# A change to a kernel

A Trainium2 kernel in raw Bass. Each change is traced through the code before it is run; then its result is given, and at the end why.

## The inputs

From the reference program:

~~~python
kernel_name = 'mk_seq_postln_d1_jaxref_r8_c8509b'
_drawn_inputs = setup_inputs
def setup_inputs(seed: int=0):
    np.random.seed(seed)
    _w = jnp.asarray
    def _L0_attn_setup():
        import jax, jax.numpy as jnp
        import numpy as np
        B, T, D, H = (2, 256, 128, 16)
        HD = D // H
        key = jax.random.key(seed)
        ks = jax.random.split(key, 9)
        w = lambda k, shp: jax.random.normal(k, shp, jnp.float32) * 0.02
        return {'x': jax.random.normal(ks[0], (B, T, D), jnp.float32), 'Wq': w(ks[1], (D, D)), 'bq': jnp.zeros((D,), jnp.float32), 'Wk': w(ks[2], (D, D)), 'bk': jnp.zeros((D,), jnp.float32), 'Wv': w(ks[3], (D, D)), 'bv': jnp.zeros((D,), jnp.float32), 'Wo': w(ks[4], (D, D)), 'bo': jnp.zeros((D,), jnp.float32), 'Wqs': w(ks[5], (3, HD)), 'bqs': jnp.zeros((3,), jnp.float32), 'Wks': w(ks[6], (3, HD)), 'bks': jnp.zeros((3,), jnp.float32), 'Wvs': w(ks[7], (3, HD)), 'bvs': jnp.zeros((3,), jnp.float32), 'temp': jnp.float32(1.0)}
    _L0_attn_in = _L0_attn_setup()
    def _L0_ffn_setup():
        import jax, jax.numpy as jnp
        import numpy as np
        HIDDEN = 128
        INTER = 512
        key = jax.random.key(seed)
        k1, k2, k3, k4, k5 = jax.random.split(key, 5)
        hidden_states = jax.random.normal(k1, (4, 256, HIDDEN), dtype=jnp.float32)
        W1 = jax.random.normal(k2, (HIDDEN, INTER), dtype=jnp.float32) * (1.0 / np.sqrt(HIDDEN))
        b1 = jax.random.normal(k3, (INTER,), dtype=jnp.float32) * 0.02
        W2 = jax.random.normal(k4, (INTER, HIDDEN), dtype=jnp.float32) * (1.0 / np.sqrt(INTER))
        b2 = jax.random.normal(k5, (HIDDEN,), dtype=jnp.float32) * 0.02
        return {'hidden_states': hidden_states, 'W1': W1, 'b1': b1, 'W2': W2, 'b2': b2}
    _L0_ffn_in = _L0_ffn_setup()
    _d = {'L0_attn_x': _L0_attn_in['x'], 'L0_attn_Wq': _L0_attn_in['Wq'], 'L0_attn_bq': _L0_attn_in['bq'], 'L0_attn_Wk': _L0_attn_in['Wk'], 'L0_attn_bk': _L0_attn_in['bk'], 'L0_attn_Wv': _L0_attn_in['Wv'], 'L0_attn_bv': _L0_attn_in['bv'], 'L0_attn_Wo': _L0_attn_in['Wo'], 'L0_attn_bo': _L0_attn_in['bo'], 'L0_attn_Wqs': _L0_attn_in['Wqs'], 'L0_attn_bqs': _L0_attn_in['bqs'], 'L0_attn_Wks': _L0_attn_in['Wks'], 'L0_attn_bks': _L0_attn_in['bks'], 'L0_attn_Wvs': _L0_attn_in['Wvs'], 'L0_attn_bvs': _L0_attn_in['bvs'], 'L0_attn_temp': _L0_attn_in['temp'], 'L0_ffn_W1': _L0_ffn_in['W1'], 'L0_ffn_b1': _L0_ffn_in['b1'], 'L0_ffn_W2': _L0_ffn_in['W2'], 'L0_ffn_b2': _L0_ffn_in['b2']}
    _x0 = _d['L0_attn_x']
    _d['L0_attn_x'] = jax.random.normal(jax.random.fold_in(jax.random.key(seed), 1), (4, 1024, 128), dtype=_x0.dtype)
    del _x0
    return _d
def setup_inputs(seed=0):
    import zlib
    import numpy as np
    out = dict(_drawn_inputs(seed))
    spreads = {'L0_attn_bq': (0.0, 0.8),
     'L0_attn_bk': (0.0, 0.8),
     'L0_attn_bv': (0.0, 0.387),
     'L0_attn_bo': (0.0, 0.1),
     'L0_attn_bqs': (0.0, 0.8),
     'L0_attn_bks': (0.0, 0.8),
     'L0_attn_bvs': (0.0, 0.8)}
    factors = {'L0_attn_Wq': 8.0,
     'L0_attn_Wk': 8.0,
     'L0_attn_Wv': 8.0,
     'L0_attn_Wqs': 8.0,
     'L0_attn_Wks': 8.0,
     'L0_attn_Wvs': 8.0,
     'L0_ffn_b1': 5.084,
     'L0_ffn_b2': 3.42}
    for name, (base, spread) in spreads.items():
        noise = np.random.default_rng([zlib.crc32(name.encode()), seed]).standard_normal(out[name].shape)
        drawn = base * np.exp(spread * noise) if base else spread * noise
        out[name] = jnp.asarray(drawn.astype(out[name].dtype))
    for name, factor in factors.items():
        out[name] = (out[name] * factor).astype(out[name].dtype)
    return out
~~~

## The kernel

This version passes the check below. Parts that the changes do not touch are left out, as marked.

~~~python
from contextlib import ExitStack
import numpy as np
import concourse.bass as bass
from concourse import mybir
F32 = mybir.dt.float32
BF16 = mybir.dt.bfloat16
ACT = mybir.ActivationFunctionType
ALU = mybir.AluOpType
AX_X = mybir.AxisListType.X
BATCH, TOK, D, H = 4, 1024, 128, 16
HD = D // H
INTER = 512
P = 128
HALF = TOK // 2
TILES = TOK // P
HT = HALF // P
GROUPS = 4
GH = H // GROUPS
UNITS = 2 * GROUPS
FC = INTER // P
KM = 6 * HD
KB = KM + 3
KS = KB + 3
WARMING = 16
C3 = 3 * H
CR = 64 + C3
VW = 32
EPS = 1e-5
ROWJ = ("max_rows", "norm", "wo", "ffn2", "v", "bd")
TWO_ONES = float(np.array([0x3F803F80], np.uint32).view(np.float32)[0])
SCORE_RING, ROW_RING = 3, 2
_W = {}
_at = 0
for _name, _width in (
    ("ident", P), ("wqT", P), ("wkT", P), ("wk", P), ("wv", P), ("selAC", CR), ("selBD", CR), ("cols", 16),
    ("wvT", P), ("wqs", P), ("bqs", H), ("bv_row", P), ("woT", P), ("bo_row", P), ("b2_row", P),
    ("w1", INTER), ("w2", INTER)):
    _W[_name] = (_at, _width)
    _at += _width
W_COLS = _at
W_FIRST = _W["wvT"][0]
COL = {"bq": 0, "bk": 1, "bv": 2, "bksAC": 3, "bvsBD": 4, "temp": 5, "sign": 6, "b1": 7}
COUNTS = {
    "weights": {"score": 1},
    "x_load": {"x": 16},
    "xT": {"score": 1},
    "ac": {"score": 1},
    "bd": {"row": 1},
    "q": {"score": 1},
    "k": {"score": 1},
    "kbias": {"score": 1},
    "v": {"row": 1},
    "split": {"split": 1, "pool_step": 3},
    "split_first": {"split": 1, "dve_step": 3},
    "store_kb": {"kb_stored": 16},
    "stage_v": {"staged": 1},
    "max_split": {"max_split": 1, "dve_step": 3},
    "max_rows": {"row": 1, "max_stored": 16},
    "resid": {"resid": 16, "resid_bo": 1},
    "norm": {"row": 1, "dve_step": 1},
    "warm": {},
    "oT": {"score": 1},
    "wo": {"row": 1},
    "stats1": {"dve_step": 1, "ln_stats": 1, "pool_step": 2, "ln1": 1, "x1_b2": 1},
    "x1T": {"score": 1},
    "ffn1": {"score": 1},
    "ffn2": {"row": 1},
    "stats2": {"dve_step": 1, "ln_stats": 1, "pool_step": 2, "out": 1, "out_stored": 16},
}
NAMES = ("score", "row", "pv", "saved", "x", "split", "stored0", "stored1", "stored2", "stored3", "kb_stored", "loaded0", "loaded1", "loaded2", "loaded3",
         "staged", "max_split", "max_stored", "shift0", "shift1", "resid", "resid_bo", "ln_stats", "ln1", "x1_b2", "out",
         "out_stored", "dve_step", "pool_step")
LOAD_DMAS, LOAD_KB_DMAS, SHIFT_DMAS, STORE_DMAS = 4, 2, 2, 6
LEAD = 12
def counts_of(job):
    kind, i = job[0], job[1]
    if kind == "store":
        return {f"stored{i}": 16 * STORE_DMAS}
    if kind == "load":
        return {f"loaded{i % GROUPS}": 16 * LOAD_DMAS}
    if kind == "load_kb":
        return {f"loaded{i % GROUPS}": 16 * LOAD_KB_DMAS}
    if kind == "max_rows":
        return COUNTS[kind] | {f"shift{i % 2}": 16 * SHIFT_DMAS}
    return COUNTS[kind]
def tail_jobs(half):
    jobs = {(0, 0): [("resid", half)], (0, 6): [("oT", half)], (0, 7): [("wo", half)], (1, 0): [("stats1", half)],
            (1, 3): [("x1T", half)], (3, 0): [("ffn2", half)], (3, 1): [("stats2", half)]}
    for t in range(HT):
        jobs[(0, t)] = jobs.get((0, t), []) + [("norm", (half, t))]
    for c, at in enumerate(((1, 4), (1, 5), (2, 4), (2, 5))):
        jobs[at] = [("ffn1", (half, c))]
    return jobs
PROJECT = {(0, 0): [("x_load", 0)], (0, 4): [("xT", 0)], (0, 5): [("xT", 1)], (1, 1): [("q", 0)], (1, 2): [("q", 1)],
           (1, 3): [("split", 0)], (1, 6): [("ac", 0)], (1, 7): [("bd", 0)], (2, 1): [("ac", 1)], (2, 2): [("bd", 1)],
           (2, 3): [("k", 0)], (2, 6): [("k", 1)], (2, 7): [("split", 1), ("kbias", 0)], (3, 4): [("kbias", 1)],
           (3, 5): [("split", 2)], (3, 6): [("v", 0)],
           (4, 6): [("store", 0), ("store_kb", 0)], (4, 7): [("store", 1)], (5, 2): [("store", 2)], (5, 3): [("store", 3)]}
PROJECT_FIRST = [("xT", 0), ("xT", 1), ("q", 0), ("q", 1), ("split_first", (0, None)), ("ac", 0), ("ac", 1), ("bd", 0),
                 ("bd", 1), ("k", 0), ("k", 1), ("kbias", 0), ("kbias", 1), ("split_first", (1, 0)),
                 ("split_first", (1, 1)), ("split_first", (2, None)), ("store", 0), ("store_kb", 0), ("load", 0),
                 ("load_kb", 0), ("store", 1), ("load", 1), ("load_kb", 1), ("store", 2), ("load", 2), ("load_kb", 2),
                 ("store", 3), ("load", 3), ("load_kb", 3), ("v", 0), ("stage_v", 0), ("stage_v", 1), ("stage_v", 2),
                 ("stage_v", 3)]
class Step:
    def __init__(self, exp=None, maxima=(), pv=None, finished=None, jobs=()):
        self.exp, self.maxima, self.pv, self.finished, self.jobs = exp, list(maxima), pv, finished, list(jobs)
def max_tiles(step):
    return [(step // TILES, n // GH, n % GH) for n in (2 * (step % TILES), 2 * (step % TILES) + 1)]
def batch_steps(project_next, tail_before):
    steps = []
    for u in range(UNITS):
        for s in range(TILES):
            jobs = []
            if s == 4 and (u + 1 < UNITS or project_next):
                jobs.append(("max_split", u + 1))
            if s == 5 and (u + 1 < UNITS or project_next):
                jobs.append(("max_rows", u + 1))
            if tail_before and (u, s) == (0, 1):
                jobs += [("load", -1), ("load_kb", -1), ("stage_v", -1)]
            if tail_before:
                jobs += tail_jobs(1).get((u, s), [])
            jobs += tail_jobs(0).get((u - GROUPS, s), [])
            if project_next:
                jobs += PROJECT.get((u, s), [])
                if u > GROUPS and s == 1:
                    jobs += [("load", u - GROUPS - 1), ("load_kb", u - GROUPS - 1), ("stage_v", u - GROUPS - 1)]
            ahead = u * TILES + s + LEAD
            maxima = max_tiles(ahead) if ahead < UNITS * TILES or project_next else []
            any_before = tail_before or (u, s) != (0, 0)
            pv = divmod(u * TILES + s - 1, TILES) if any_before else None
            steps.append(Step((u, s), maxima, pv, u - 1 if s == 0 and any_before else None, jobs))
    if not project_next:
        steps.append(Step(None, [], (UNITS - 1, TILES - 1), UNITS - 1))
    return steps
def opening_steps():
    steps = [Step(jobs=[("weights", 0), ("x_load", 0)] + PROJECT_FIRST)]
    for step in range(LEAD):
        chain = [("max_split", 0), ("max_rows", 0)] if step == TILES else []
        steps.append(Step(maxima=max_tiles(step), jobs=chain))
    steps[-1].jobs.append(("warm", 0))
    return steps
def closing_steps():
    return [Step(jobs=j) for _, j in sorted(tail_jobs(1).items())]
class Segment:
    def __init__(self, steps):
        self.steps = steps
        self.total = dict.fromkeys(NAMES, 0)
        self.number = {}
        for n, step in enumerate(steps):
            if step.exp:
                for hh in range(GH):
                    self._count("score", ("exp", step.exp, hh))
            for tile in step.maxima:
                self._count("row", ("max", tile))
            if step.pv:
                self._count("pv", step.pv)
            if step.finished is not None:
                self._count("saved", step.finished)
            for job in step.jobs:
                for name, by in counts_of(job).items():
                    self._count(name, job, by)
    def _count(self, name, key, by=1):
        self.total[name] += by
        self.number[name, key] = self.total[name]
    def after(self, name, key):
        return self.base[name] + self.number.get((name, key), 0)
def build(nc, x, w, out):
    opening = Segment(opening_steps())
    first = Segment(batch_steps(True, False))
    middle = Segment(batch_steps(True, True))
    last = Segment(batch_steps(False, True))
    closing = Segment(closing_steps())
    loops = BATCH - 2
    def start_of(segment, i=0):
        before = {opening: [], first: [opening], middle: [opening, first], last: [opening, first] + [middle] * loops,
                  closing: [opening, first] + [middle] * loops + [last]}[segment]
        base = {n: sum(s.total[n] for s in before) for n in NAMES}
        if segment is middle:
            base = {n: i * middle.total[n] + base[n] if middle.total[n] else base[n] for n in NAMES}
        segment.base = base
        segment.opening, segment.closing = segment is opening, segment is closing
        segment.batch = {opening: -1, first: 0, middle: i + 1, last: BATCH - 1, closing: BATCH}[segment]
    def program(eng, emit):
        for segment in (opening, first):
            start_of(segment)
            emit(segment)
        with eng.Fori(0, loops) as i:
            start_of(middle, i)
            emit(middle)
        for segment in (last, closing):
            start_of(segment)
            emit(segment)
    def wait(eng, sem, count):
        if not isinstance(count, int) or count > 0:
            eng.wait_ge(sem, count)
    def last_of_group(i):
        return (GROUPS + i if i >= 0 else -1, TILES - 1)
    def alone(eng):
        eng.nop(nofuse=True)
    with ExitStack() as ctx:
        def sb(name, shape, dt):
            return ctx.enter_context(nc.sbuf_tensor(name, shape, dt))
        wt = sb("wt", [P, W_COLS], F32)
# ... lines 205 to 242 left out
        row_bank = [ctx.enter_context(nc.psum_tensor(f"row_bank{i}", [P, TOK], F32)) for i in range(ROW_RING)]
        score_bank = [ctx.enter_context(nc.psum_tensor(f"score_bank{i}", [P, HALF], F32)) for i in range(SCORE_RING)]
        pv_bank = ctx.enter_context(nc.psum_tensor("pv_bank", [P, HALF], F32))
        stacked = [nc.dram_tensor(f"stacked_{n}", (P, 6, TOK), BF16, kind="Internal").ap() for n in "qk"]
        stacked_kb = nc.dram_tensor("stacked_kb", (H, 3, TOK), BF16, kind="Internal").ap()
        stacked_max = nc.dram_tensor("stacked_max", (2, GH * 3 * HT, P), BF16, kind="Internal").ap()
        S = {n: ctx.enter_context(nc.semaphore(n)) for n in
# ... lines 250 to 253 left out
              "shift1_loaded", "resid_loaded", "resid_biased", "ln_stats", "rstd_ready", "ln1_done", "x1_biased", "out_ready", "out_stored",
              "dve_step", "pool_step")}
        group_stored = [S[f"group{g}_stored"] for g in range(GROUPS)]
        group_loaded = [S[f"group{g}_loaded"] for g in range(GROUPS)]
        shift_loaded = [S["shift0_loaded"], S["shift1_loaded"]]
        def W(name, a=0, n=None, rows=slice(0, P)):
            at, width = _W[name]
            return wt[rows, at + a:at + (width if n is None else a + n)]
        def col(name, i=0, rows=slice(0, P)):
            return W("cols", COL[name] + i, 1, rows)
        def half_of(t, h):
            return t[:, h * HALF:(h + 1) * HALF]
        def by_tile(bank):
            return bank.rearrange("p (t d) -> p t d", d=D)
        def head_rows(hh):
            return 64 * (hh % 2), hh // 2
        block = ctx.enter_context(nc.Block())
        @block.tensor
        def _(pe):
            def emit(seg):
                def score_slot(key):
                    n = seg.number["score", key] - 1
                    wait(pe, S["score_read"], seg.base["score"] + max(n - SCORE_RING + 1, 0))
                    return score_bank[n % SCORE_RING]
                def row_slot(key):
                    n = seg.number["row", key] - 1
                    wait(pe, S["row_read"], seg.base["row"] + max(n - ROW_RING + 1, 0))
                    return row_bank[n % ROW_RING]
                def scores(u, c, hh):
                    r, pair = head_rows(hh)
                    qh, g = divmod(u, GROUPS)
                    bank = score_slot(("exp", (u, c), hh))
                    rows = slice(r, r + KS)
                    nc.tensor.matmul(bank[:], k_op[rows, 2 * g + pair, c * P:(c + 1) * P],
                                     q_op[rows, 2 * g + pair, qh * HALF:(qh + 1) * HALF],
                                     start=True, stop=True).then_inc(S["score_filled"], 1)
                def max_pass(tiles):
                    for tile in tiles:
                        unit, t, hh = tile
                        r, pair = head_rows(hh)
                        qh, g = divmod(unit % UNITS, GROUPS)
                        if t == 0 and hh == 0:
                            wait(pe, group_loaded[g], seg.after(f"loaded{g}", ("load_kb", g)) if unit >= UNITS
                                 or unit < 2 else seg.after(f"loaded{g}", ("load_kb", g - GROUPS)))
                        bank = row_slot(("max", tile))
                        q0 = qh * HALF + t * P
                        for kh in range(2):
                            mm = nc.tensor.matmul(half_of(bank, kh), q_op[r:r + KB, 2 * g + pair, q0:q0 + P],
                                                  half_of(k_op[r:r + KB, 2 * g + pair], kh), start=True, stop=True)
                            if kh:
                                mm.then_inc(S["row_filled"], 1)
                            yield
                def values(u, c):
                    g = u % GROUPS
                    wait(pe, S["score_read"], seg.after("score", ("exp", (u, c), GH - 1)))
                    if c == 0:
                        wait(pe, S["attn_saved"], seg.after("saved", u - 1))
                        if u < GROUPS:
                            wait(pe, S["values_staged"], seg.after("staged", ("stage_v", u - GROUPS)))
                    for hh in range(GH):
                        mm = nc.tensor.matmul(pv_bank[VW * hh:VW * (hh + 1), :], v_cur[:, c, GH * g + hh, :],
                                              probs[:, c % 2, hh, :], start=(c == 0), stop=(c == TILES - 1))
                    mm.then_inc(S["pv_done"], 1)
                def job(kind, i):
                    if kind == "weights":
                        pe.wait_ge(S["w_first"], 16)
                        bank = score_slot((kind, i))
                        for n, (a, s, b) in enumerate((("wk", "selAC", "bk"), ("wv", "selBD", "bv"))):
                            nc.tensor.matmul(bank[:, n * CR:(n + 1) * CR], W(a), W(s), start=True, stop=True)
                            mm = nc.tensor.matmul(bank[0:CR, 2 * CR + n:2 * CR + n + 1], W(s), col(b),
                                                  start=True, stop=True)
                        mm.then_inc(S["score_filled"], 1)
                    elif kind == "xT":
                        wait(pe, S["x_loaded"], seg.after("x", ("x_load", 0)))
                        bank = score_slot((kind, i))
                        for t in range(HT):
                            mm = nc.tensor.transpose(bank[:, t * P:(t + 1) * P], x_in[:, HT * i + t, :], W("ident"))
                        mm.then_inc(S["score_filled"], 1)
                    elif kind in ("q", "ac"):
                        wait(pe, S["score_read"], seg.after("score", ("xT", i)))
                        if kind == "ac" and seg.opening:
                            pe.wait_ge(S["score_read"], seg.after("score", ("weights", 0)))
                        bank = score_slot((kind, i))
                        lhs, rows = (W("wqT"), P) if kind == "q" else (w_ac[:, 0:CR], CR)
                        nc.tensor.matmul(bank[0:rows, :], lhs, half_of(xT, i), start=True,
                                         stop=True).then_inc(S["score_filled"], 1)
                    elif kind == "bd":
                        bank = row_slot((kind, i))
                        nc.tensor.matmul(bank[0:CR, 0:HALF], w_ac[:, CR:2 * CR], half_of(xT, i), start=True,
                                         stop=True).then_inc(S["row_filled"], 1)
                    elif kind == "k":
                        wait(pe, S["row_read"], seg.after("row", ("bd", i)))
                        if seg.opening and i == 0:
                            pe.wait_ge(S["prepared"], 5)
                        bank = score_slot((kind, i))
                        nc.tensor.matmul(bank[:], W("wkT"), half_of(xT, i), start=True, stop=False)
                        nc.tensor.matmul(bank[:], wqs_s[0:CR, :], half_of(cross[0:CR], i), start=False,
                                         stop=True).then_inc(S["score_filled"], 1)
                    elif kind == "kbias":
                        bank = score_slot((kind, i))
                        nc.tensor.matmul(bank[0:H, :], bqs_s[0:CR, :], half_of(cross[0:CR], i), start=True,
                                         stop=True).then_inc(S["score_filled"], 1)
                    elif kind == "v":
                        if seg.opening:
                            pe.wait_ge(S["w_rest"], 16)
                        bank = by_tile(row_slot((kind, i))[:])
                        for t in range(TILES):
                            mm = nc.tensor.matmul(bank[:, t, :], xT[:, t * P:(t + 1) * P], W("wvT"),
                                                  start=True, stop=True)
                        mm.then_inc(S["row_filled"], 1)
                    elif kind == "max_rows":
                        wait(pe, S["max_split"], seg.after("max_split", ("max_split", i)))
                        bank = row_slot((kind, i))[:].bitcast(BF16)
                        alone(pe)
                        nc.tensor.transpose(bank[0:GH * 3 * HT, 0:P], max_parts[:].rearrange("p h r t -> p (h r t)"),
                                            ident_b[:]).then_inc(S["row_filled"], 1)
                    elif kind == "norm":
                        half, t = i
                        wait(pe, S["attn_saved"], seg.after("saved", GROUPS - 1 if half == 0 else -1))
                        bank = by_tile(row_slot((kind, i))[:])
                        for g in range(GROUPS):
                            mm = nc.tensor.transpose(bank[:, g, :], attn[:, half, g, t * P:(t + 1) * P], W("ident"))
                        mm.then_inc(S["row_filled"], 1)
                    elif kind == "warm":
                        for _ in range(WARMING):
                            nc.tensor.matmul(pv_bank[:], ident_b[:], half_of(parts[0][:, 0, :], 0),
                                             start=True, stop=True)
                    elif kind == "oT":
                        wait(pe, S["row_read"], seg.after("row", ("norm", (i, HT - 1))))
                        bank = score_slot((kind, i))
                        for t in range(HT):
                            mm = nc.tensor.transpose(bank[:, t * P:(t + 1) * P], o_tok[:, t, :], W("ident"))
                        mm.then_inc(S["score_filled"], 1)
                    elif kind == "wo":
                        wait(pe, S["score_read"], seg.after("score", ("oT", i)))
                        bank = by_tile(row_slot((kind, i))[:])
                        for t in range(HT):
                            mm = nc.tensor.matmul(bank[:, t, :], oT[:, t * P:(t + 1) * P], W("woT"),
                                                  start=True, stop=True)
                        mm.then_inc(S["row_filled"], 1)
                    elif kind == "x1T":
                        wait(pe, S["ln1_done"], seg.after("ln1", ("stats1", i)))
                        bank = score_slot((kind, i))
                        for t in range(HT):
                            mm = nc.tensor.transpose(bank[:, t * P:(t + 1) * P], x1[:, t, :], W("ident"))
                        mm.then_inc(S["score_filled"], 1)
                    elif kind == "ffn1":
                        half, c = i
                        wait(pe, S["score_read"], seg.after("score", ("x1T", half)))
                        bank = score_slot((kind, i))
                        nc.tensor.matmul(bank[:], W("w1", c * P, P), x1T[:], start=True,
                                         stop=True).then_inc(S["score_filled"], 1)
                    elif kind == "ffn2":
                        wait(pe, S["score_read"], seg.after("score", ("ffn1", (i, FC - 1))))
                        bank = by_tile(row_slot((kind, i))[:])
                        for t in range(HT):
                            for c in range(FC):
                                mm = nc.tensor.matmul(bank[:, t, :], hid[:, c, t * P:(t + 1) * P], W("w2", c * P, P),
                                                      start=(c == 0), stop=(c == FC - 1))
                        mm.then_inc(S["row_filled"], 1)
                for step in seg.steps:
                    rows = max_pass(step.maxima)
                    if step.exp:
                        u, c = step.exp
                        if c == 0:
                            key = ("max_rows", u)
                            wait(pe, shift_loaded[u % 2], seg.after(f"shift{u % 2}", key))
                        for hh in range(GH):
                            if hh == GH - 1 and not step.maxima and step.pv:
                                values(*step.pv)
                            scores(u, c, hh)
                            next(rows, None)
                    for _ in rows:
                        pass
                    for kind, i in step.jobs:
                        if kind == "max_rows":
                            job(kind, i)
                    if step.pv and (step.maxima or not step.exp):
                        values(*step.pv)
                    for kind, i in step.jobs:
                        if not (kind == "max_rows"):
                            job(kind, i)
            program(pe, emit)
        @block.scalar
        def _(act):
            def emit(seg):
                def filled(key):
                    n = seg.number["score", key] - 1
                    wait(act, S["score_filled"], seg.base["score"] + n + 1)
                    return score_bank[n % SCORE_RING]
                def job(kind, i):
                    if kind == "weights":
                        bank = filled((kind, i))
                        nc.scalar.activation(w_ac[:], bank[:, 0:2 * CR], ACT.Identity)
                        nc.scalar.activation(b_ac[0:CR, 0:1], bank[0:CR, 2 * CR:2 * CR + 1], ACT.Identity,
                                             bias=col("bksAC", rows=slice(0, CR)))
                        nc.scalar.activation(b_ac[0:CR, 1:2], bank[0:CR, 2 * CR + 1:2 * CR + 2], ACT.Identity,
                                             bias=col("bvsBD", rows=slice(0, CR))).then_inc(S["score_read"], 1)
                    elif kind == "xT":
                        bank = filled((kind, i))
                        nc.scalar.activation(half_of(xT, i), bank[:], ACT.Identity).then_inc(S["score_read"], 1)
                    elif kind == "ac":
                        bank = filled((kind, i))
                        if seg.opening and i == 0:
                            act.wait_ge(S["score_read"], seg.after("score", ("weights", 0)))
                        nc.scalar.activation(half_of(k3v[0:CR], i), bank[0:CR, :], ACT.Identity,
                                             bias=b_ac[0:CR, 0:1]).then_inc(S["score_read"], 1)
                    elif kind in ("q", "k", "kbias"):
                        bank = filled((kind, i))
                        which = ("q", "k", "kbias").index(kind)
                        if i == 0:
                            wait(act, S["parts_split"], seg.base["split"])
                        if kind == "q":
                            if seg.opening and i == 0:
                                act.wait_ge(S["prepared"], 1)
                            nc.scalar.activation(half_of(val[0], i), bank[:], ACT.Identity, scale=col("temp"),
                                                 bias=bq_t[:]).then_inc(S["score_read"], 1)
                        elif kind == "k":
                            nc.scalar.activation(half_of(val[1], i), bank[:], ACT.Identity,
                                                 bias=col("bk")).then_inc(S["score_read"], 1)
                        else:
                            nc.scalar.activation(half_of(val[2][0:H], i), bank[0:H, :],
                                                 ACT.Identity).then_inc(S["score_read"], 1)
                    elif kind == "oT":
                        bank = filled((kind, i))
                        nc.scalar.activation(oT[:], bank[:], ACT.Identity).then_inc(S["score_read"], 1)
                    elif kind == "x1T":
                        bank = filled((kind, i))
                        nc.scalar.activation(x1T[:], bank[:], ACT.Identity).then_inc(S["score_read"], 1)
                    elif kind == "ffn1":
                        bank = filled((kind, i))
                        nc.scalar.activation(hid[:, i[1], :], bank[:], ACT.Relu,
                                             bias=col("b1", i[1])).then_inc(S["score_read"], 1)
                for step in seg.steps:
                    if step.exp:
                        u, c = step.exp
                        wait(act, S["pv_done"], seg.after("pv", divmod(TILES * u + c - 2, TILES)))
                        for hh in range(GH):
                            bank = filled(("exp", (u, c), hh))
                            nc.scalar.activation(probs[:, c % 2, hh, :], bank[:], ACT.Exp).then_inc(S["score_read"], 1)
                    if step.finished is not None:
                        wait(act, S["pv_done"], seg.after("pv", step.pv))
                        qh, g = divmod(step.finished % UNITS, GROUPS)
                        nc.scalar.activation(attn[:, qh, g, :], pv_bank[:], ACT.Identity).then_inc(S["attn_saved"], 1)
                    for kind, i in step.jobs:
                        job(kind, i)
            act.wait_ge(S["w_first"], 16)
            program(act, emit)
        @block.vector
        def _(dve):
            done = [0]
            def emit(seg):
                done[0] = 0
                def then(ins):
                    done[0] += 1
                    ins.then_inc(S["dve_step"], 1)
                    dve.wait_ge(S["dve_step"], seg.base["dve_step"] + done[0])
                def filled(key):
                    n = seg.number["row", key] - 1
                    wait(dve, S["row_filled"], seg.base["row"] + n + 1)
                    return row_bank[n % ROW_RING]
                def statistics(tiles):
                    for t in tiles:
                        last = nc.vector.bn_stats(stats[:, t, :], pre_ln[:, t, :])
                    return last
                def mean_and_variance(to, done_sem):
                    then(statistics(range(HT // 2, HT)))
                    alone(dve)
                    for t in range(HT):
                        last = nc.vector.bn_aggr(mean_var[:, t, :], stats[:, t, :])
                    last.then_inc(S["ln_stats"], 1)
                    if seg.closing:
                        dve.wait_ge(S["rstd_ready"], 1 if to is x1 else 2)
                        if to is y:
                            dve.wait_ge(S["out_stored"], seg.base["out_stored"])
                        for t in range(HT):
                            last = nc.vector.tensor_scalar(to[:, t, :], pre_ln[:, t, :], mean_var[:, t, 0:1],
                                                           rstd[:, t:t + 1], ALU.subtract, ALU.mult)
                        last.then_inc(done_sem, 1)
                def job(kind, i):
                    if kind == "bd":
                        bank = filled((kind, i))
                        dve.wait_ge(S["score_read"], seg.after("score", ("ac", i)))
                        nc.vector.scalar_tensor_tensor(out=half_of(cross[0:CR], i), in0=bank[0:CR, 0:HALF],
                                                       scalar=b_ac[0:CR, 1:2], in1=half_of(k3v[0:CR], i),
                                                       op0=ALU.add, op1=ALU.mult).then_inc(S["row_read"], 1)
                    elif kind == "split_first":
                        which, half = i
                        rows, name = ((P, "q"), (P, "k"), (H, "kbias"))[which]
                        cols = slice(0, TOK) if half is None else slice(HALF * half, HALF * (half + 1))
                        v, part, r = val[which][0:rows, cols], parts[which][0:rows, :, cols], rest[0:rows, cols]
                        dve.wait_ge(S["score_read"], seg.after("score", (name, 1 if half is None else half)))
                        wait(dve, S["parts_split"], seg.after("split", (kind, i)) - 1)
                        then(nc.vector.tensor_copy(part[:, 0, :], v))
                        then(nc.vector.tensor_tensor(r, v, part[:, 0, :], ALU.subtract))
                        then(nc.vector.tensor_copy(part[:, 1, :], r))
                        nc.vector.tensor_tensor(part[:, 2, :], r, part[:, 1, :],
                                                ALU.subtract).then_inc(S["parts_split"], 1)
                    elif kind == "v":
                        bank = filled((kind, i))
                        wait(dve, S["values_staged"], seg.after("staged", ("stage_v", -1)))
                        bv = W("bv_row").unsqueeze(1).broadcast_to([P, TILES, D])
                        nc.vector.tensor_tensor(v_next[:], by_tile(bank[:]), bv, ALU.add).then_inc(S["row_read"], 1)
                    elif kind == "max_split":
                        buf = i % 2
                        tile = ("max", (i, HT - 1, GH - 1))
                        dve.wait_ge(S["row_read"], seg.after("row", tile))
                        nm, r = neg_max[:, buf], max_rest
                        then(nc.vector.tensor_copy(max_parts[:, :, 0, :], nm))
                        then(nc.vector.tensor_tensor(r[:, 0], nm, max_parts[:, :, 0, :], ALU.subtract))
                        then(nc.vector.tensor_copy(max_parts[:, :, 1, :], r[:, 0]))
                        nc.vector.tensor_tensor(max_parts[:, :, 2, :], r[:, 0], max_parts[:, :, 1, :],
                                                ALU.subtract).then_inc(S["max_split"], 1)
                    elif kind == "max_rows":
                        bank = filled((kind, i))
                        wait(dve, S["max_stored"], seg.after("max_stored", (kind, i)) - 16)
                        nc.vector.tensor_copy(max_row[:], bank[:].bitcast(BF16)[0:GH * 3 * HT, 0:P])\
                            .then_inc(S["row_read"], 1)
                    elif kind == "norm":
                        bank = filled((kind, i))
                        heads = bank[:, 0:GROUPS * P].rearrange("p (h r) -> p h r", r=VW)
                        then(nc.vector.reciprocal(recip[:, i[1], :], heads[:, :, HD]))
                        nc.vector.tensor_tensor(o_tok[:, i[1], :].rearrange("p (h d) -> p h d", d=HD),
                                                heads[:, :, 0:HD], recip[:, i[1], :].unsqueeze(2).broadcast_to([P, H, HD]),
                                                ALU.mult).then_inc(S["row_read"], 1)
                    elif kind == "wo":
                        bank = filled((kind, i))
                        wait(dve, S["resid_biased"], seg.after("resid_bo", ("resid", i)))
                        wait(dve, S["out_ready"], seg.after("out", ("stats2", i)) - 1)
                        b = by_tile(bank[:, 0:HALF])
                        nc.vector.tensor_tensor(pre_ln[:], b, resid_bo[:], ALU.add).then_inc(S["row_read"], 1)
                        dve.wait_ge(S["row_read"], seg.after("row", (kind, i)))
                        statistics(range(HT // 2))
                    elif kind == "ffn2":
                        bank = filled((kind, i))
                        wait(dve, S["x1_biased"], seg.after("x1_b2", ("stats1", i)))
                        b = by_tile(bank[:, 0:HALF])
                        nc.vector.tensor_tensor(pre_ln[:], b, x1_b2[:], ALU.add).then_inc(S["row_read"], 1)
                        dve.wait_ge(S["row_read"], seg.after("row", (kind, i)))
                        statistics(range(HT // 2))
                    elif kind == "stats1":
                        mean_and_variance(x1, S["ln1_done"])
                    elif kind == "stats2":
                        mean_and_variance(y, S["out_ready"])
                for step in seg.steps:
                    for tile in step.maxima:
                        unit, t, hh = tile
                        bank = filled(("max", tile))
                        nc.vector.tensor_reduce(neg_max[:, unit % 2, hh, t:t + 1], bank[:], AX_X, ALU.max,
                                                negate=True).then_inc(S["row_read"], 1)
                    for kind, i in step.jobs:
                        job(kind, i)
            nc.vector.memset(k_op[:].rearrange("p a t -> p (a t)").bitcast(F32), TWO_ONES).then_inc(S["cleared"], 1)
            dve.wait_ge(S["w_first"], 16)
            nc.vector.tensor_scalar(bq_t[:], col("bq"), col("temp"), None, ALU.mult).then_inc(S["prepared"], 1)
            nc.vector.tensor_copy(ident_b[:], W("ident")).then_inc(S["prepared"], 1)
# ... lines 610 to 617 left out
        def _(pool):
            def emit(seg):
                done = [0]
                def then(ins):
                    done[0] += 1
                    ins.then_inc(S["pool_step"], 1)
                    pool.wait_ge(S["pool_step"], seg.base["pool_step"] + done[0])
                    alone(pool)
# ... lines 626 to 638 left out
                def job(kind, i):
                    if kind == "split":
                        rows = H if i == 2 else P
                        v, part, r = val[i][0:rows, :], parts[i], rest[0:rows, :]
                        pool.wait_ge(S["score_read"], seg.after("score", (("q", "k", "kbias")[i], 1)))
                        alone(pool)
                        for g in range(GROUPS):
                            wait(pool, group_stored[g], seg.base[f"stored{g}"])
                            alone(pool)
                        wait(pool, S["kb_stored"], seg.base["kb_stored"])
                        alone(pool)
                        then(nc.gpsimd.tensor_copy(part[0:rows, 0, :], v))
                        then(nc.gpsimd.tensor_tensor(r, v, part[0:rows, 0, :], ALU.subtract))
                        then(nc.gpsimd.tensor_copy(part[0:rows, 1, :], r))
                        nc.gpsimd.tensor_tensor(part[0:rows, 2, :], r, part[0:rows, 1, :],
                                                ALU.subtract).then_inc(S["parts_split"], 1)
                    elif kind == "stage_v":
                        pool.wait_ge(S["row_read"], seg.after("row", ("v", min(i, 0))))
                        if not seg.opening:
                            pool.wait_ge(S["pv_done"], seg.after("pv", last_of_group(i)))
                        alone(pool)
                        g = i % GROUPS
                        heads = slice(GH * g, GH * (g + 1))
                        nc.gpsimd.tensor_copy(v_cur[:, :, heads, 0:HD],
                                              v_next[:].rearrange("p t (h d) -> p t h d", d=HD)[:, :, heads, :])\
                            .then_inc(S["values_staged"], 1)
                    elif kind == "resid":
                        wait(pool, S["resid_loaded"], seg.after("resid", (kind, i)))
                        wait(pool, S["ln1_done"], seg.after("ln1", ("stats1", i)) - 1)
                        nc.gpsimd.tensor_tensor(resid_bo[:], resid_in[:],
                                                W("bo_row").unsqueeze(1).broadcast_to([P, HT, D]),
                                                ALU.add).then_inc(S["resid_biased"], 1)
                    elif kind == "stats1":
                        last = normalise(x1, (kind, i))
                        if last:
                            last.then_inc(S["ln1_done"], 1)
                        pool.wait_ge(S["ln1_done"], seg.after("ln1", (kind, i)))
                        nc.gpsimd.tensor_tensor(x1_b2[:], x1[:], W("b2_row").unsqueeze(1).broadcast_to([P, HT, D]),
                                                ALU.add).then_inc(S["x1_biased"], 1)
                    elif kind == "stats2":
                        wait(pool, S["out_stored"], seg.after("out_stored", (kind, i)) - 16)
                        last = normalise(y, (kind, i))
                        if last:
                            last.then_inc(S["out_ready"], 1)
# ... lines 683 to 694 left out
        def _(sp):
            def batch_rows(t, b, half=None):
                rows = t[bass.ds(b, 1)].rearrange("b (t p) d -> p (b t) d", p=P)
                return rows if half is None else rows[:, half * HT:(half + 1) * HT, :]
            def emit(seg):
                def job(kind, i):
# ... lines 701 to 729 left out
                    elif kind == "load":
                        g = i % GROUPS
                        sp.wait_ge(group_stored[g], seg.after(f"stored{g}", ("store", i)))
                        alone(sp)
                        if not seg.opening:
                            sp.wait_ge(S["pv_done"], seg.after("pv", last_of_group(i)))
                        for j in range(2):
# ... lines 737 to 743 left out
                    elif kind == "load_kb":
# ... lines 745 to 747 left out
                        for j in range(2):
                            heads = slice(GH * g + j, GH * (g + 1), 2)
                            sp.dma_start(k_op[64 * j + KM:64 * j + KB, 2 * g:2 * g + 2, :],
                                         stacked_kb[heads].rearrange("h r t -> r h t")).then_inc(group_loaded[g], 16)
                    elif kind == "max_rows":
                        sp.wait_ge(S["row_read"], seg.after("row", (kind, i)))
                        sp.dma_start(stacked_max[i % 2], max_row[:]).then_inc(S["max_stored"], 16)
# ... lines 755 to 785 left out
    def put(name, a, at=0):
        a = np.atleast_2d(a)
        w[0:a.shape[0], _W[name][0] + at:_W[name][0] + at + a.shape[1]] = a
# ... lines 789 to 811 left out
def kernel(**inputs):
    import concourse.bacc as bacc
    from concourse.bass_utils import run_bass_kernel_spmd
    nc = bacc.Bacc("TRN2", target_bir_lowering=False, num_devices=1)
    arrays = {"x": np.ascontiguousarray(inputs["L0_attn_x"]), "weights": pack(inputs)}
    x, w = (nc.dram_tensor(n, a.shape, F32, kind="ExternalInput").ap() for n, a in arrays.items())
    out = nc.dram_tensor("out", (BATCH, TOK, D), F32, kind="ExternalOutput").ap()
    build(nc, x, w, out)
    return run_bass_kernel_spmd(nc, [arrays], core_ids=[0]).results[0]["out"]
~~~

## The check

Each version is built for the chip and then run in the instruction-level simulator with its race detector on. The run must end, and the outputs must be finite and agree with the reference within bounds. A version can fail by a data race, a semaphore race, a deadlock, NaN or inf, wrong values, a read of memory that it has not written, or a refusal by the build. The simulator fills memory that was never written with NaN and refuses most reads of bytes that still belong to an earlier tile.

## Change 1, to the kernel above

~~~diff
--- before.py
+++ after.py
@@ -26,7 +26,6 @@
 CR = 64 + C3
 VW = 32
 EPS = 1e-5
-ROWJ = ("max_rows", "norm", "wo", "ffn2", "v", "bd")
 TWO_ONES = float(np.array([0x3F803F80], np.uint32).view(np.float32)[0])
 SCORE_RING, ROW_RING = 3, 2
 _W = {}
@@ -426,12 +425,12 @@
                     for _ in rows:
                         pass
                     for kind, i in step.jobs:
-                        if kind == "max_rows":
+                        if False:
                             job(kind, i)
                     if step.pv and (step.maxima or not step.exp):
                         values(*step.pv)
                     for kind, i in step.jobs:
-                        if not (kind == "max_rows"):
+                        if not (False):
                             job(kind, i)
             program(pe, emit)
         @block.scalar
~~~

### Trace

1. The diff, in order.
   - Hunk 1 deletes the constant `ROWJ`, touching no buffer, bank or semaphore.
   - Hunk 2a makes the early tensor-engine job loop test `if False:`, so it emits nothing.
   - Hunk 2b makes the late loop test `if not (False):`, so it emits every job. The `max_rows` transpose (reads `max_parts` and `ident_b`, writes a `row_bank` slot, waits on `max_split` and `row_read`, increments `row_filled`) thus moves from before `values(*step.pv)` to after it.

2. Hunk 1: is `ROWJ` read anywhere? In the printed lines it occurs only at its definition. The old loops compare with the literal `"max_rows"`. Several ranges are left out, so a use there cannot be excluded, but nothing printed points to one.

3. Does the order of `row_bank` fills still match the numbering? `Segment` counts maxima, then `pv`, then jobs in list order. For s == 5, `batch_steps` appends `("max_rows", u + 1)` before tail jobs and `PROJECT` jobs; `max_split` is at s == 4.
   - First segment, (0, 5): the list is `max_rows 1`, `xT 1`. The late loop emits in that order.
   - Middle, (0, 5): `max_rows 1`, `norm (1, 5)`, `xT 1`. Row fills are two maxima, max_rows, norm, as before.
   - Middle, (4, 5): `max_rows 5`, `norm (0, 5)`, again the same.
   - Opening step for `step == TILES`: maxima, then `max_split 0`, `max_rows 0`. There is no `pv`, so the emission is unchanged.

   `values` uses no row slot and increments only `pv_done`. Every `row_filled` increment therefore keeps its number, and `n % ROW_RING` keeps its bank. The vector engine also runs maxima and then jobs in list order, so its `filled` counts agree.

4. Does the moved transpose create a cycle? At (u, 5) the `pv` is (u, 4), so `values` waits only for `score_read` of exp (u, 4), hh 3; the `c == 0` waits do not apply. Before that, `scores(u, 5, 3)` has waited on its ring slot. With index n, it needs `score_read` to reach n - 2, which covers exp (u, 5, 0) and hence exp (u, 4, 3). The `values` wait is already satisfied at that point. It cannot depend on the later `max_rows`, so the moved job is only delayed by four matmuls. The deadlock question closes.

5. Does a later consumer get starved? `max_rows u+1` feeds the vector engine's copy into `max_row`, then the store by `sp` and the shift loads. The first tensor-engine wait on `shift` for u+1 is at (u + 1, 0), two steps after s == 6 begins. The maxima at (u, 6) need row slots, whose `row_read` includes the max_rows copy. The transpose is issued in step 5, before those slots, so the copy can run.

6. The last segment: maxima exist while `u * 8 + s + 12 < 64`, so (6, 5), with 65, has none. There `values` runs inside the score loop before the last `scores`, and `max_rows 7` already came after it. The early loop gave the same relative order, so that trip does not change. At (4, 5), 49 is below 64 and step 3's reordering applies as in the other segments.

7. Is anything ordered by `pv_done` that formerly implied the transpose was finished? `pv_done` of (u, 4) now fires before it. The scalar engine uses (u, 4) to let exp (u, 6) overwrite `probs[:, 0]`; it touches neither `max_parts` nor the row bank. `load` and `stage_v` use `last_of_group`, a (g, 7) value, emitted a step later and still behind the transpose. Rewriting `max_parts` at the next `max_split` follows the vector engine's own `max_rows` job, which waits on `row_filled` for that transpose. The ordering holds.

8. Does the transpose read ready data and a free bank? Its lines are untouched: `wait(pe, S["max_split"], ...)`, `row_slot`, `alone(pe)`, then the transpose. `pv_bank` and `row_bank` are separate tensors, and the `start=True` at c == 0 for `pv_bank` acts on its own bank: the Trainium skill limits a `first_mm` clear to the 2 KiB bank holding the output. Interleaving between c = 4 and c = 5 therefore leaves the open accumulation group intact. The transpose formerly sat between c = 3 and c = 4.

9. Weighing: the riskiest access is the transpose reading `max_parts` later than the `pv_done` increment. It closes on the vector engine's `filled((kind, i))` before any rewrite. Fill order, waits and banks all keep their numbers. The residue is an unseen use of `ROWJ`. The forecast is that this version passes.

Verdict before the run: it passes the check (chance of passing: 96 in 100).

### Result

The version passed the check.

## Why change 1 passed

A near version deadlocked:

~~~text
DeadlockException: Deadlock detected!
simulate(): machine quiescent with 18 timeline(s) still parked — deadlock:
  core 0 I-10400: parked on SemWait { wait: SyncWait { sync_type: semaphore, id: 108, ant_name: Some("row_read"), wait_mode: sem_ge_imm, wait_value: Some(116), wait_reg: None }, receive_overhead_ns: 0 }
  core 0 I-5750: parked on SemWait { wait: SyncWait { sync_type: semaphore, id: 109, ant_name: Some("pv_done"), wait_mode: sem_ge_imm, wait_value: Some(32), wait_reg: None }, receive_overhead_ns: 8 }
[cut]
~~~

From that version to this one:

~~~diff
--- before.py
+++ after.py
@@ -27,5 +27,4 @@
 VW = 32
 EPS = 1e-5
-ROWJ = ("max_rows", "norm", "wo", "ffn2", "v", "bd")
 TWO_ONES = float(np.array([0x3F803F80], np.uint32).view(np.float32)[0])
 SCORE_RING, ROW_RING = 3, 2
@@ -427,10 +426,10 @@
                         pass
                     for kind, i in step.jobs:
-                        if True:
+                        if False:
                             job(kind, i)
                     if step.pv and (step.maxima or not step.exp):
                         values(*step.pv)
                     for kind, i in step.jobs:
-                        if not (True):
+                        if not (False):
                             job(kind, i)
             program(pe, emit)
~~~

The order `values` before the remaining jobs matters at step (4, 0) of the first segment. There `step.pv` is (3, 7) and the jobs include `("norm", (0, 0))`, whose emission starts with `wait(pe, S["attn_saved"], seg.after("saved", GROUPS - 1 if half == 0 else -1))`. The scalar engine raises `attn_saved` only after `wait(act, S["pv_done"], seg.after("pv", step.pv))`, which is 32. The increment to 32 comes from `values(3, 7)` on the tensor engine.

This version keeps `values(*step.pv)` ahead of the loop under `if not (False):`, so the chain runs forward. The near version's `if True:` put every job first: `norm` waits for the save, the save for `pv_done` 32, and `values(3, 7)` stands behind `norm`. The message's `pv_done` 32 fits the scalar engine's wait. Its `row_read` 116 is the number of `max_rows` 5, so it is likely the sync engine parked downstream.

Moving `max_rows` itself behind `values` is harmless. `values(u, 4)` needs only exp reads that never depend on that transpose, and the row numbering is unchanged. The rule comes from the code: one in-order queue must not place a wait ahead of the work that satisfies it.

On a chip. No chip run of this version is shown, and a pass in the simulator leaves that open.

The trace in hindsight. The forecast was right. Steps 3 and 4 decided it: fill order is kept, and `values` at s == 5 does not wait on `max_rows`.

Step 3 is false in "`norm (1, 5)`", "`norm (0, 5)`" and "two maxima, max_rows, norm". HT is 4, so `norm` stands only at s = 0 to 3. Middle (0, 5) has `max_rows 1`, `xT 1`, and the row fills are two maxima and `max_rows`.

Step 7 is false in "a (g, 7) value, emitted a step later". `last_of_group(i)` is (4 + i, 7), or (-1, 7), and `values(u, 7)` is emitted at (u + 1, 0), three steps after (u, 5). The order still holds.

Step 2 rested on left-out lines; the pass settles its doubt about `ROWJ` for the run.

To carry over. When a job moves across other work on one in-order queue, follow each of its waits through the other engines to the instruction that satisfies it, and check that this instruction is not behind the wait; check also that ring numbering still equals emission order.
